# A change to a kernel

A Trainium2 kernel in raw Bass. Each change is traced through the code before it is run; then its result is given, and at the end why.

## The inputs

From the reference program:

~~~python
kernel_name = 'mk_gnn_resnorm_d4_gnn_r32_5c7e2c'
~~~

The reference program's inputs, by name, type and shape:

~~~text
x: float32 [3125, 96]
src: int32 [103125]
dst: int32 [103125]
edge_attr_96: float32 [103125, 96]
edge_weight: float32 [103125]
L0_gnn_weight: float32 [96, 96]
L0_gnn_bias: float32 [96]
L1_gnn_W1: float32 [96, 96]
L1_gnn_b1: float32 [96]
L1_gnn_W2: float32 [96, 96]
L1_gnn_b2: float32 [96]
L1_gnn_W3: float32 [96, 96]
L1_gnn_b3: float32 [96]
L2_gnn_W1: float32 [96, 96]
L2_gnn_b1: float32 [96]
L2_gnn_W2: float32 [96, 96]
L2_gnn_b2: float32 [96]
L2_gnn_gn1_w: float32 [96]
L2_gnn_gn1_b: float32 [96]
L2_gnn_gn1_a: float32 [96]
L2_gnn_gn2_w: float32 [96]
L2_gnn_gn2_b: float32 [96]
L2_gnn_gn2_a: float32 [96]
L3_gnn_Wq: float32 [96, 96]
L3_gnn_bq: float32 [96]
L3_gnn_Wk: float32 [96, 96]
L3_gnn_bk: float32 [96]
L3_gnn_We: float32 [96, 96]
L3_gnn_be: float32 [96]
L3_gnn_Wv: float32 [96, 96]
L3_gnn_bv: float32 [96]
~~~

## The kernel

This version passes the check below. Parts that the changes do not touch are left out, as marked.

~~~python
from contextlib import ExitStack
import numpy as np
import concourse.bass as bass
from concourse import mybir
F32 = mybir.dt.float32
BF16 = mybir.dt.bfloat16
I32 = mybir.dt.int32
ALU = mybir.AluOpType
ACT = mybir.ActivationFunctionType
AX = mybir.AxisListType
P = 128
HALF_P = P // 2
N = 3125
D = 96
E = 103125
HEADS = 8
HD = D // HEADS
NT = -(-N // P)
NPAD = NT * P
LAST = N - (NT - 1) * P
COLS = 3136
BANK = 512
# ... lines 23 to 25 left out
PB = 5
G = 8
NG = -(-E // (P * G))
ET = NG * G
EPAD = ET * P
# ... lines 31 to 36 left out
LANES = N // NT
# ... lines 38 to 43 left out
QPARTS = 3
Q_LANES = QPARTS * SPAN_Q
NQ = ET // Q4
SLOTS = 8
ROUNDS = NQ // SLOTS
ROWW = D + HEADS
# ... lines 50 to 52 left out
LN_EPS = 1e-5
# ... lines 54 to 56 left out
class Phase:
    def __init__(self, nc, stack, name):
        self.nc, self.stack, self.name, self.sems = nc, stack, name, []
        stack.callback(self.end)
    def end(self):
        self.nc.clear_and_free_semaphores(self.sems)
        self.nc.all_engine_barrier()
    def sb(self, name, shape, dt=F32):
        return self.stack.enter_context(self.nc.sbuf_tensor(f"{self.name}_{name}", shape, dt))
    def ps(self, name, shape):
        return self.stack.enter_context(self.nc.psum_tensor(f"{self.name}_{name}", shape, F32))
    def sem(self, name):
        self.sems.append(self.nc.alloc_semaphore(f"{self.name}_{name}"))
        return self.sems[-1]
# ... lines 71 to 86 left out
def reaches(step, n):
    return not isinstance(step, int) or step >= n
def later(i, s, n):
    return i + (s + n) // SLOTS, (s + n) % SLOTS
def build_adjacency(nc, key, w_cols, src_flat, dst_flat, key_dram, dstf_dram, adj):
    ctx = ExitStack()
    with ctx:
        mem = Phase(nc, ctx, "build_adjacency")
# ... lines 95 to 106 left out
        before = mem.sb("before", [P, P], BF16)
# ... lines 108 to 129 left out
        block = ctx.enter_context(nc.Block())
        @block.sync
        def _(sp):
# ... lines 133 to 138 left out
            def load(g, s):
                keys = key_dram[bass.ds(g * (G * P), G * P)].partition_broadcast(P)
                sp.dma_start(keyrow[:, s, :], keys).then_inc(row_landed[s], 16)
# ... lines 142 to 150 left out
        def _(act):
            act.wait_ge(zero_ready, 1)
            zeros = zero[:, :].unsqueeze(1).broadcast_to((P, 2, COLS))
            rows = adj[0:DUMP, :].rearrange("(t p c) two -> t p (c two)", p=P, c=COLS)
            with act.Fori(0, NT) as t:
                act.dma_start(rows[bass.ds(t, 1)].squeeze(0).rearrange("p (a c) -> p a c", a=2),
                              zeros).then_inc(zeroed, 16)
            act.dma_start(adj[DUMP:CELLS, :].rearrange("(p a) two -> p (a two)", p=P),
                          zero[:, 0:4 * G]).then_inc(zeroed, 16)
# ... lines 160 to 271 left out
def layer_norm_stats(nc, dve, act_mem, x, mean, sd, var_ready, sd_ready, n):
    st, dif, var = act_mem
# ... lines 274 to 291 left out
        last = nc.vector.tensor_scalar(out[:, t, :], x[:, t, :], mean[:, t:t + 1], sd[:, t:t + 1], ALU.subtract, ALU.mult)
    return last
def first_pass(nc, x_nm, adj, adj_count, adj_weight, x, agg):
    ctx = ExitStack()
    with ctx:
        mem = Phase(nc, ctx, "first_pass")
# ... lines 298 to 314 left out
        block = ctx.enter_context(nc.Block())
# ... lines 316 to 319 left out
        def _(sp):
            sp.dma_start(x[:], x_nm).then_inc(loaded, 16)
            def load(t, s):
                sp.dma_start(pair[:, s], rows[bass.ds(t, 1)].squeeze(0)).then_inc(pair_landed[s], 16)
            def store(t, s):
                sp.wait_ge(counts_ready, t + 1)
                sp.dma_start(count_rows[bass.ds(t, 1)].squeeze(0), count[:, s]).then_inc(stored[s], 16)
                sp.wait_ge(weights_ready, t + 1)
                sp.dma_start(weight_rows[bass.ds(t, 1)].squeeze(0), weight[:, s]).then_inc(stored[s], 16)
# ... lines 329 to 407 left out
    ctx = ExitStack()
    with ctx:
        mem = Phase(nc, ctx, "add_edges")
# ... lines 411 to 455 left out
        block = ctx.enter_context(nc.Block())
# ... lines 457 to 495 left out
        def _(pool):
            nc.gpsimd.iota(iota_i[:], pattern=[[1, PLACES]], base=0, channel_multiplier=0).then_inc(iota_ready, 1)
            for b in range(NT - 2):
                pool.wait_ge(converted, b + 1)
                nc.gpsimd.memset(strip[:, 0, :, slot(b)], 0.0).then_inc(cleared, 1)
                pool.wait_ge(weights_stored[b % SLOTS_B], 16 * (b // SLOTS_B + 1))
                nc.gpsimd.memset(strip[:, 1, :, slot(b)], 0.0).then_inc(cleared, 1)
# ... lines 503 to 711 left out
def graph_layers(nc, w_blocks, c_blocks, weights, rows, columns, kvq_w, kvq_b, kv_dram, q3_dram, ident, ci, x, eps, last_stored):
# ... lines 713 to 716 left out
    CHUNKS = NT // PB
    D3 = 3 * D
    ctx = ExitStack()
    with ctx:
        mem = Phase(nc, ctx, "graph_layers")
# ... lines 722 to 747 left out
        st = mem.sb("st", [P, 6])
        mv = mem.sb("mv", [P, 2])
        sd = mem.sb("sd", [P, 1])
# ... lines 751 to 788 left out
        var_ready = mem.sem("var_ready")
        sd_ready = mem.sem("sd_ready")
# ... lines 791 to 804 left out
        out_ready = mem.sem("out_ready")
# ... lines 806 to 818 left out
        block = ctx.enter_context(nc.Block())
        L = LANES
# ... lines 821 to 830 left out
        def chunk(c):
            return slice(PB * c, PB * (c + 1))
# ... lines 833 to 835 left out
        def _(sp):
            c_rows = c_blocks[:, L + 1, :].rearrange("b (t c) -> t b c", c=P)[:, :, 0:L]
            def load(j):
                if count_job(j):
                    n, s = c_index(j), c_index(j) % C_SLOTS
                    if n >= C_SLOTS:
                        before = n - C_SLOTS if n - C_SLOTS < NT else n - C_SLOTS + 3 * NT
                        sp.wait_ge(acc_done, before + 1)
                    sp.dma_start(c_tab[s][:].rearrange("p t c -> p (t c)"), c_blocks[j % NT]).then_inc(c_landed[s], 16)
                else:
                    n, s = w_index(j), w_index(j) % W_SLOTS
                    if n >= W_SLOTS:
                        sp.wait_ge(acc_done, j - W_SLOTS + 1)
                    sp.dma_start(w_tab[s][:].rearrange("p t c -> p (t c)"), w_blocks[j % NT]).then_inc(w_landed[s], 16)
# ... lines 850 to 895 left out
        def _(act):
# ... lines 897 to 910 left out
            def deviation(b):
                act.wait_ge(var_ready, b + 1)
                nc.scalar.activation(sd[:], mv[:, 1:2], ACT.Sqrt, bias=eps[:, 0:1]).then_inc(sd_ready, 1)
# ... lines 914 to 927 left out
            for k in range(PASSES):
# ... lines 929 to 958 left out
                if k > 3:
# ... lines 960 to 968 left out
                    for c in range(CHUNKS):
# ... lines 970 to 975 left out
                        else:
# ... lines 977 to 981 left out
                            for u in range(PB):
                                done = nc.scalar.activation(x[0:L, PB * c + u, :], y5[c % 2][0:L, u, :], ACT.Identity,
                                                            bias=shift5[0:L, u:u + 1], scale=sd5[0:L, u:u + 1])
# ... lines 985 to 990 left out
        def _(pe):
# ... lines 992 to 1041 left out
            for j in range(JOBS):
# ... lines 1043 to 1071 left out
                if b == NT - 1 and k > 3:
                    turned(j)
                    product(j)
                    def half(c):
# ... lines 1076 to 1113 left out
        def _(dve):
# ... lines 1115 to 1174 left out
            def normalise(j, n):
# ... lines 1176 to 1225 left out
            def stats(j):
                dve.wait_ge(prod_copied, j - 4 * NT + 1)
                nc.vector.bn_stats(gst[:, j % NT, :], feat[(j // NT) % 2][:, nodes(j % NT)])
# ... lines 1229 to 1258 left out
            def layer_out(c):
                a = y5[c % 2]
                dve.wait_ge(hT_turned, CHUNKS + c + 1)
                nc.vector.tensor_tensor(a[0:L], rows_of(c), x[0:L, chunk(c), :], ALU.add).then_inc(turn_read, 1)
# ... lines 1263 to 1331 left out
def first_layer_out(nc, ws, biases, ident, adj_weight, x, agg, w_deg, eps):
    ctx = ExitStack()
    with ctx:
        mem = Phase(nc, ctx, "first_layer_out")
# ... lines 1336 to 1338 left out
        bias = mem.sb("bias0", [P, D])
# ... lines 1340 to 1344 left out
        stats = (mem.sb("st", [P, NT, 6]), mem.sb("dif", [P, NT]), mem.sb("var", [P, NT]))
        mean = mem.sb("mean", [P, NT])
        sd = mem.sb("sd", [P, NT])
# ... lines 1348 to 1362 left out
        var_ready = mem.sem("var_ready")
        sd_ready = mem.sem("sd_ready")
        block = ctx.enter_context(nc.Block())
        @block.sync
        def _(sp):
            sp.dma_start(w0[:], ws).then_inc(loaded, 16)
            sp.dma_start(bias[:], biases.partition_broadcast(P)).then_inc(loaded, 16)
            blocks = adj_weight.rearrange("n c -> (n c)")[0:(NT - 1) * (P * COLS + P)].rearrange("(t m) -> t m", t=NT - 1)
            whole = blocks[:, 0:P * COLS].rearrange("t (p c) -> p t c", p=P)[:, :, 0:P]
            rest = adj_weight[N - LAST:N, N - LAST:N]
            sp.dma_start(loop[:, 0:NT - 1, :], whole).then_inc(loop_landed, 16)
            sp.dma_start(loop[0:LAST, NT - 1, 0:LAST], rest).then_inc(loop_landed, 16)
            sp.wait_ge(loop_ready, 1)
            sp.dma_start(whole, loop[:, 0:NT - 1, :]).then_inc(loop_stored, 16)
            sp.dma_start(rest, loop[0:LAST, NT - 1, 0:LAST]).then_inc(loop_stored, 16)
            sp.wait_ge(loop_stored, 32)
        @block.scalar
        def _(act):
            act.wait_ge(xT_ps, 1)
            nc.scalar.copy(xT[:], acc[0:D, 0:NPAD]).then_inc(xT_ready, 1)
            act.wait_ge(cj_max, 1)
            nc.scalar.activation(cj[:], cj[:], ACT.Sqrt).then_inc(cj_sqrt, 1)
            act.wait_ge(var_ready, 1)
            nc.scalar.activation(sd[:], stats[2][:], ACT.Sqrt, bias=eps[:, 0:1]).then_inc(sd_ready, 1)
# ... lines 1387 to 1440 left out
def convolutions(nc, adj_count, adj_weight, weights, rows, columns, ident, x, w_deg, eps):
    W_PASSES, C_PASSES = 3, 2
    SLOTS = PB
    NG_READY = NT // PB
    ctx = ExitStack()
    with ctx:
        mem = Phase(nc, ctx, "convolutions")
# ... lines 1448 to 1459 left out
        stats = (mem.sb("st2", [P, NT, 6]), mem.sb("dif2", [P, NT]), mem.sb("var2", [P, NT]))
        mean = mem.sb("mean2", [P, NT])
        sd = mem.sb("sd2", [P, NT])
# ... lines 1463 to 1483 left out
        turned_ps = mem.sem("turned_ps")
        turned_read = mem.sem("turned_read")
        var_ready = mem.sem("var_ready")
        sd_ready = mem.sem("sd_ready")
        block = ctx.enter_context(nc.Block())
# ... lines 1489 to 1491 left out
        def _(sp):
# ... lines 1493 to 1496 left out
            for k in range(8):
                sp.dma_start(cols[:, k:k + 1], columns[k].unsqueeze(1)).then_inc(loaded, 16)
            def load(k, i, j):
                tile = tables[k].rearrange("(t p) c -> t p c", p=P)[bass.ds(SLOTS * i + j, 1)].squeeze(0)
                sp.dma_start(table[:, j, 0:N], tile[:, 0:N]).then_inc(table_landed[j], 16)
# ... lines 1502 to 1509 left out
        def _(act):
            act.wait_ge(dis_max, 1)
            nc.scalar.activation(dis[:], dis[:], ACT.Sqrt).then_inc(dis_sqrt, 1)
            for k in range(PASSES):
                def hand_over(i):
                    act.wait_ge(g_ready, NG_READY * k + i + 1)
                    for j in range(SLOTS):
                        if not (k == 0 and isinstance(i, int)):
                            act.wait_ge(tiles_done, k * NT + SLOTS * i + j - SLOTS + 1)
                        nc.scalar.copy(lhs[j][:], g[:, bass.ds(SLOTS * i + j, 1), :].squeeze(1)).then_inc(lhs_ready, 1)
# ... lines 1520 to 1524 left out
                if k >= W_PASSES:
                    n = k - W_PASSES
                    act.wait_ge(gvar_ready, n + 1)
                    nc.scalar.activation(gs[:, 1:2], gs[:, 0:1], ACT.Sqrt, bias=eps[0:D, 1:2]).then_inc(gsd_ready, 1)
# ... lines 1529 to 1532 left out
                if k in (W_PASSES - 1, PASSES - 1):
                    act.wait_ge(var_ready, 1 if k < W_PASSES else 2)
                    nc.scalar.activation(sd[:], stats[2][:], ACT.Sqrt, bias=eps[:, 0:1]).then_inc(sd_ready, 1)
        @block.tensor
        def _(pe):
# ... lines 1538 to 1540 left out
            for k in range(PASSES):
                if products:
                    pe.wait_ge(product_read, min(products, W_PASSES))
                if turns:
                    pe.wait_ge(turned_read, turns)
# ... lines 1546 to 1568 left out
                if k == W_PASSES - 1:
# ... lines 1570 to 1573 left out
                    last.then_inc(turned_ps, 1)
                    turns += 1
                if k >= W_PASSES:
# ... lines 1577 to 1581 left out
                    last.then_inc(turned_ps, 1)
                    turns += 1
        @block.vector
        def _(dve):
# ... lines 1586 to 1592 left out
            dve.sem_inc(set_up, 1)
# ... lines 1594 to 1600 left out
            for k in range(PASSES):
                dve.wait_ge(sums_ready, k + 1)
                nc.vector.tensor_copy(agg[:, HALF:N], acc[0:D, HALF:N]).then_inc(agg_ready, 1)
                if k < W_PASSES:
# ... lines 1605 to 1629 left out
                    if k == W_PASSES - 1:
# ... lines 1631 to 1633 left out
                        dve.wait_ge(turned_ps, 1)
                        nc.vector.tensor_copy(xT[:], acc[0:D, 0:NPAD]).then_inc(turned_read, 1)
# ... lines 1636 to 1667 left out
                if n == 0:
                    nc.vector.tensor_copy(xT[:, 0:N], agg[:, 0:N])
                    dve.wait_ge(turned_ps, 2)
                    nc.vector.tensor_copy(by_bank(g), node_major(acc)).then_inc(turned_read, 1)
                    dve.drain()
                    dve.sem_inc(g_ready, NG_READY)
                else:
                    dve.wait_ge(turned_ps, 3)
                    nc.vector.tensor_copy(by_bank(tmp), node_major(acc)).then_inc(turned_read, 1)
# ... lines 1677 to 1681 left out
def examine_edges(nc, src_i, dst_i, dst_cols, src_cols, dst_flat, dstf_dram, key, dst_f, rel, minus_node, first_node, is_sorted, ident, eps):
    ctx = ExitStack()
    with ctx:
        mem = Phase(nc, ctx, "examine_edges")
# ... lines 1686 to 1709 left out
        block = ctx.enter_context(nc.Block())
        @block.sync
        def _(sp):
            sp.dma_start(dst_i[:], dst_cols).then_inc(loaded, 16)
            sp.dma_start(src_i[:], src_cols).then_inc(loaded, 16)
            sp.dma_start(fdst_i[:], dst_flat).then_inc(flat_loaded, 16)
            sp.wait_ge(flat_ready, 1)
            sp.dma_start(dstf_dram.rearrange("(p a) -> p a", p=P), fdst[:]).then_inc(flat_stored, 16)
            sp.wait_ge(flat_stored, 16)
        @block.gpsimd
        def _(pool):
            nc.gpsimd.iota(lane_i[:], pattern=[[1, 1]], base=0, channel_multiplier=1).then_inc(lane_ready, 1)
            nc.gpsimd.iota(block_i[:], pattern=[[LANES, NT + 2], [0, 2 * ROUND]], base=-LANES, channel_multiplier=0)
            nc.gpsimd.memset(ident[:], 0.0)
            pool.drain()
            nc.gpsimd.affine_select(out=ident[:], in_=ident[:], compare_op=ALU.not_equal, fill=1.0, base=0,
                                    pattern=[[-1, P]], channel_multiplier=1).then_inc(consts_ready, 1)
        @block.tensor
        def _(pe):
            pe.wait_ge(dst_ready, 1)
            nc.tensor.matmul(ps_first[:, 0:BANK], ones[0:1, :], dst_f[0:1, 0:BANK], start=True, stop=True)
            nc.tensor.matmul(ps_first[:, BANK:ET], ones[0:1, :], dst_f[0:1, BANK:ET], start=True, stop=True).then_inc(first_ps, 1)
            pe.wait_ge(outside_ready, 1)
            nc.tensor.matmul(ps_out[:], ones[:, 0:1], outside[:], start=True, stop=True).then_inc(out_ps, 1)
# ... lines 1734 to 1784 left out
def attention_tables(nc, kvq_w, kvq_b, kv_dram, q_dram, ident, x):
    ctx = ExitStack()
    with ctx:
        mem = Phase(nc, ctx, "attention_tables")
# ... lines 1789 to 1800 left out
        block = ctx.enter_context(nc.Block())
        H = 4 * BANK // P
        @block.sync
        def _(sp):
            sp.dma_start(wkvq[0:D, :], kvq_w).then_inc(loaded, 16)
            sp.dma_start(wkvq[D:D + 1, :], kvq_b).then_inc(loaded, 16)
            sp.wait_ge(ones_ready, 1)
            sp.dma_start(q_dram[NPAD:Q_ROWS, :], zero[:]).then_inc(tables_stored, 16)
            sp.wait_ge(kvq_read[0], NT // 2 + 1)
            sp.wait_ge(kvq_read[1], NT // 2)
            sp.dma_start(kv_dram.rearrange("(t p) c -> p t c", p=P), kvq[:, :, 0:2 * D]).then_inc(tables_stored, 16)
            sp.dma_start(q_dram[0:NPAD, :].rearrange("(t p) c -> p t c", p=P), kvq[:, :, 2 * D:3 * D]).then_inc(tables_stored, 16)
            sp.wait_ge(tables_stored, 48)
        @block.scalar
        def _(act):
            act.wait_ge(xT_ps, 1)
            nc.scalar.copy(xT[0:D, 0:H * P], acc[0:D, 0:H * P]).then_inc(xT_ready, 1)
            act.wait_ge(xT_ps, 2)
            nc.scalar.copy(xT[0:D, H * P:NPAD], acc[0:D, 0:NPAD - H * P]).then_inc(xT_ready, 1)
            for t in range(0, NT, 2):
                act.wait_ge(kvq_ps, t + 1)
                at = (t % 4) * BANK
                nc.scalar.copy(kvq[:, t, :], acc[:, at:at + 3 * D]).then_inc(kvq_read[0], 1)
        @block.tensor
        def _(pe):
# ... lines 1826 to 1835 left out
            for t in range(NT):
                if t >= 4:
                    pe.wait_ge(kvq_read[t % 2], t // 2 - 1)
                at = (t % 4) * BANK
                nc.tensor.matmul(acc[:, at:at + 3 * D], xT[:, t * P:(t + 1) * P], wkvq[:], start=True, stop=True).then_inc(kvq_ps, 1)
        @block.vector
        def _(dve):
            nc.vector.memset(zero[:], 0.0)
            nc.vector.memset(xT[D:D + 1, :], 1.0).then_inc(ones_ready, 1)
            for t in range(1, NT, 2):
# ... lines 1846 to 1852 stand in the diff
        iota_i = mem.sb("viota_i", [P, SPAN_Q], I32)
        iota = mem.sb("viota", [P, SPAN_Q])
        wes = mem.sb("vwe", [D + 1, D])
# ... lines 1856 to 1862 left out
        src4 = [mem.sb(f"vsrc4_{s}", [P, Q4], I32) for s in range(SLOTS)]
        kv = [mem.sb(f"vkv{s}", [P, Q4, 2 * D]) for s in range(SLOTS)]
        prod = mem.sb("vprod", [P, Q4, D])
# ... lines 1866 to 1875 stand in the diff
        one_ready = mem.sem("one_ready")
        edges_landed = [mem.sem(f"edges_landed{s}") for s in range(SLOTS)]
        src_ready = mem.sem("src_ready")
# ... lines 1879 to 1884 left out
        exp_ready = mem.sem("exp_ready")
        msg_ready = mem.sem("msg_ready")
        sums_ready = mem.sem("sums_ready")
# ... lines 1888 to 1895 stand in the diff
            sp.dma_start(wes[:], we).then_inc(loaded, 16)
            sp.wait_ge(ones_ready, 1)
            q3_rows = q3_dram.rearrange("n (k c) -> (n k) c", k=QPARTS)
            def load(i, s):
                q = SLOTS * i + s
                if reaches(q, SLOTS):
                    sp.wait_ge(far_ready, q - SLOTS + 1)
                    sp.wait_ge(eq_ready, q - SLOTS + 1)
                sp.dma_start(attr[0:D, s, :], attr_T[:, bass.ds(q * (Q4 * P), Q4 * P)]).then_inc(edges_landed[s], 16)
# ... lines 1905 to 1917 stand in the diff
            def gather(i, s):
                q = SLOTS * i + s
                pool.wait_ge(src_ready, q + 1)
                if reaches(q, SLOTS):
                    pool.wait_ge(msg_ready, q - SLOTS + 1)
                pool.sem_inc(past_waits, 1)
                for k in range(Q4):
                    nc.gpsimd.indirect_dma_start(
                        out=kv[s][:, k, :], out_offset=None, in_=kv_dram,
                        in_offset=bass.IndirectOffsetOnAxis(ap=src4[s][:, k:k + 1], axis=0)).then_inc(kv_landed[s], 16)
# ... lines 1928 to 1935 left out
        def _(act):
            def indices(i, s):
# ... lines 1938 to 1940 left out
                nc.scalar.activation(src4[s][:], src_i[:, bass.ds(q * Q4, Q4)], ACT.Copy).then_inc(src_ready, 1)
            def turned_hot(i, s):
                q = SLOTS * i + s
                act.wait_ge(edges_landed[s], 48 * (i + 1))
                nc.scalar.activation(far[s % 2][:], drow[:, s, :], ACT.Abs, bias=minus_node[0:Q_LANES, bass.ds(q, 1)]).then_inc(far_ready, 1)
                act.wait_ge(far_ready, q + 1)
                if reaches(q, SLOTS):
                    act.wait_ge(eq_ready, q - SLOTS + 1)
                nc.scalar.activation(hot_T[s][:].rearrange("p k e -> p (k e)"), far[s % 2][:], ACT.Relu, scale=-1.0,
                                     bias=one[0:Q_LANES]).then_inc(hot_T_ready, 1)
            def weigh(i, s):
                act.wait_ge(clip_ready, SLOTS * i + s + 1)
                nc.scalar.activation(msg[s][:, :, D:ROWW], score[:], ACT.Exp,
                                     scale=1.0 / float(np.sqrt(np.float32(HD)))).then_inc(exp_ready, 1)
            for s in range(SLOTS):
                indices(0, s)
            act.wait_ge(one_ready, 1)
            turned_hot(0, 0)
            turned_hot(0, 1)
            for s in range(SLOTS):
                weigh(0, s)
                indices(1, s)
                turned_hot(*later(0, s, 2))
            with act.Fori(1, ROUNDS - 1) as i:
                for s in range(SLOTS):
                    weigh(i, s)
                    indices(i + 1, s)
                    turned_hot(*later(i, s, 2))
            for s in range(SLOTS):
                weigh(ROUNDS - 1, s)
                if SLOTS * ROUNDS + s < NQ:
                    indices(ROUNDS, s)
                if SLOTS * (ROUNDS - 1) + s + 2 < NQ:
                    turned_hot(*later(ROUNDS - 1, s, 2))
            for s in range(NQ - SLOTS * ROUNDS):
                weigh(ROUNDS, s)
        @block.tensor
        def _(pe):
            pe.wait_ge(loaded, 16)
            def edges(i, s):
                q = SLOTS * i + s
                pe.wait_ge(edges_landed[s], 48 * (i + 1))
                pe.wait_ge(hot_T_ready, q + 1)
                if reaches(q, 2):
# ... lines 1985 to 1990 left out
            def add_up(i, s):
# ... lines 1992 to 1994 left out
                if reaches(q, 2):
                    pe.wait_ge(sums_added, q - 1)
# ... lines 1997 to 2022 stand in the diff
            nc.vector.memset(attr[D:D + 1, :, :], 1.0).then_inc(ones_ready, 1)
            nc.vector.memset(sums_T[:], 0.0)
# ... lines 2025 to 2027 left out
            def prepare(i, s):
                q = SLOTS * i + s
                if reaches(q, SLOTS):
                    dve.wait_ge(sums_ready, q - SLOTS + 1)
                nc.vector.tensor_tensor(hot[s][:], iota[:].unsqueeze(1).broadcast_to((P, Q4, SPAN_Q)),
                                        rel[:, bass.ds(q * Q4, Q4)].unsqueeze(2).broadcast_to((P, Q4, SPAN_Q)),
                                        ALU.is_equal).then_inc(hot_ready, 1)
            def attend(i, s):
# ... lines 2036 to 2042 left out
                nc.vector.reduce_sum(score[:].rearrange("p k h -> p (k h)"), prod[:].rearrange("p k (h c) -> p (k h) c", c=HD), axis=AX.X)
                dve.drain()
                nc.vector.tensor_scalar(score[:], score[:], CLIP, -CLIP, ALU.min, ALU.max).then_inc(clip_ready, 1)
            def weigh(i, s):
                dve.wait_ge(exp_ready, SLOTS * i + s + 1)
                nc.vector.tensor_tensor(msg[s][:, :, 0:D].rearrange("p k (h c) -> p k h c", c=HD),
                                        kv[s][:, :, D:2 * D].rearrange("p k (h c) -> p k h c", c=HD),
                                        msg[s][:, :, D:ROWW].unsqueeze(3).broadcast_to((P, Q4, HEADS, HD)),
                                        ALU.mult).then_inc(msg_ready, 1)
            def add(i, s):
                q = SLOTS * i + s
# ... lines 2054 to 2059 stand in the diff
                attend(0, s)
                prepare(*later(0, s, 2))
# ... lines 2062 to 2082 stand in the diff
        mem = Phase(nc, ctx, "attention_general")
        dstf = mem.sb("adstf", [P, ET])
        dst_off = mem.sb("adst_off", [P, ET])
        dump_i = mem.sb("adump_i", [P, 1], I32)
        dump = mem.sb("adump", [P, 1])
        before = mem.sb("abefore", [P, P])
        zero = mem.sb("azero", [P, 26 * ROWW])
# ... lines 2090 to 2125 left out
        block = ctx.enter_context(nc.Block())
        CLIP = 5.0 * float(np.sqrt(np.float32(HD)))
        @block.sync
        def _(sp):
            sp.dma_start(wes[:], we).then_inc(loaded, 16)
            sp.wait_ge(attr_ones, 1)
            def load(q, s, first=False):
                if not first:
                    sp.wait_ge(prep_ready, q - 1)
                    sp.wait_ge(e_ready, q - 1)
                sp.dma_start(attr[0:D, s, :], attr_T[:, bass.ds(q * (Q4 * P), Q4 * P)]).then_inc(edges_landed[s], 16)
                sp.dma_start(drow[:, s, :], dstf_dram[bass.ds(q * (Q4 * P), Q4 * P)].partition_broadcast(P)).then_inc(edges_landed[s], 16)
# ... lines 2138 to 2142 left out
            for k in range(Q4):
                sp.wait_ge(row_landed[k], 16 * NQ)
# ... lines 2145 to 2147 left out
        def _(pool):
# ... lines 2149 to 2165 left out
            def scatter(q, s, k):
# ... lines 2167 to 2170 left out
                pool.sem_inc(past_waits, 1)
# ... lines 2172 to 2175 left out
            def step(q, s, first=False):
                pool.wait_ge(prep_ready, q + 1)
                if not first:
                    pool.wait_ge(msg_ready, q - 1)
                pool.sem_inc(past_waits, 1)
                for k in range(Q4):
                    gather(q, s, k)
                    if not isinstance(q, int) or q > 0:
                        if k == 0:
                            pool.wait_ge(pay_ready, q)
                        scatter(q - 1, 1 - s, k)
# ... lines 2187 to 2191 left out
            pool.wait_ge(pay_ready, NQ)
# ... lines 2193 to 2195 left out
        def _(act):
# ... lines 2197 to 2199 left out
            def step(q, s, first=False):
                act.wait_ge(clip_ready, q + 1)
                nc.scalar.activation(msg[s][:, :, D:ROWW], score[:], ACT.Exp, scale=1.0 / float(np.sqrt(np.float32(HD)))).then_inc(exp_ready, 1)
                act.wait_ge(sums_ready, q + 1)
                if not first:
                    for k in range(Q4):
                        act.wait_ge(row_landed[k], 16 * (q - 1))
                nc.scalar.copy(pay[s][:], ps_m[s][:]).then_inc(pay_ready, 1)
# ... lines 2208 to 2300 left out
def attention_out(nc, total, x, eps, out):
    ctx = ExitStack()
    with ctx:
        mem = Phase(nc, ctx, "attention_out")
        stats = (mem.sb("st3", [P, NT, 6]), mem.sb("dif3", [P, NT]), mem.sb("var3", [P, NT]))
        mean = mem.sb("mean3", [P, NT])
        sd = mem.sb("sd3", [P, NT])
        z = mem.sb("z", [P, NT, HEADS])
        res = mem.sb("res", [P, NT, D])
        result = mem.sb("result", [P, NT, D])
        var_ready = mem.sem("var_ready")
        sd_ready = mem.sem("sd_ready")
        out_ready = mem.sem("out_ready")
        out_stored = mem.sem("out_stored")
        block = ctx.enter_context(nc.Block())
        @block.sync
        def _(sp):
            sp.wait_ge(out_ready, 1)
            sp.dma_start(out[0:(NT - 1) * P, :].rearrange("(t p) d -> p t d", p=P), result[:, 0:NT - 1, :]).then_inc(out_stored, 16)
            sp.dma_start(out[(NT - 1) * P:N, :], result[0:LAST, NT - 1, :]).then_inc(out_stored, 16)
            sp.wait_ge(out_stored, 32)
        @block.scalar
        def _(act):
            act.wait_ge(var_ready, 1)
            nc.scalar.activation(sd[:], stats[2][:], ACT.Sqrt, bias=eps[:, 0:1]).then_inc(sd_ready, 1)
        @block.vector
        def _(dve):
            nc.vector.tensor_scalar(z[:], total[:, :, D:ROWW], 1e-6, None, ALU.add)
            dve.drain()
            nc.vector.reciprocal(z[:], z[:])
            dve.drain()
            nc.vector.tensor_tensor(res[:].rearrange("p t (h c) -> p t h c", c=HD),
                                    total[:, :, 0:D].rearrange("p t (h c) -> p t h c", c=HD),
                                    z[:].unsqueeze(3).broadcast_to((P, NT, HEADS, HD)), ALU.mult)
            dve.drain()
# ... lines 2336 to 2413 stand in the diff
    adj = dram("adj", [CELLS, 2])
    adj_count = dram("adj_count", [NPAD, COLS])
    adj_weight = dram("adj_weight", [NPAD, COLS])
    key_dram = dram("key_dram", [EPAD])
    dstf_dram = dram("dstf_dram", [EPAD])
    kv_dram = dram("kv_dram", [NPAD, 2 * D])
    q_dram = dram("q_dram", [Q_ROWS, D])
    sums_dram = [dram(f"sums_dram{i}", [ACC_ROWS, ROWW]) for i in range(NACC)]
    q3_dram = nc.dram_tensor("q3_dram", [N + P, QPARTS * D], BF16).ap()
    w_blocks = dram("w_blocks", [NT, P, NT * LANES])
    c_blocks = nc.dram_tensor("c_blocks", [NT, P, NT * P], BF16).ap()
    columns = [a[f"L2_gnn_{k}"] for k in ("b1", "gn1_w", "gn1_b", "gn1_a", "b2", "gn2_w", "gn2_b", "gn2_a")]
    with (
        nc.sbuf_tensor("ident", [P, P], F32) as ident,
        nc.sbuf_tensor("eps", [P, 2], F32) as eps,
        nc.sbuf_tensor("src_i", [P, ET], I32) as src_i,
        nc.sbuf_tensor("dst_i", [P, ET], I32) as dst_i,
        nc.sbuf_tensor("rel", [P, ET], F32) as rel,
        nc.sbuf_tensor("minus_node", [P, NQ], F32) as minus_node,
        nc.sbuf_tensor("first_node", [1, NQ], I32) as first_node,
        nc.sbuf_tensor("is_sorted", [1, 1], I32) as is_sorted,
        nc.sbuf_tensor("key", [P, ET], F32) as key,
        nc.sbuf_tensor("dst_f", [P, ET], F32) as dst_f,
        nc.sbuf_tensor("ci", [P, NT], F32) as ci,
    ):
        examine_edges(nc, src_i, dst_i, a["dst_cols"], a["src_cols"], a["dst_flat"], dstf_dram, key, dst_f, rel, minus_node, first_node, is_sorted,
                      ident, eps)
        in_order = nc.values_load(is_sorted[0:1, 0:1], min_val=0, max_val=1)
        with nc.If(in_order == 1):
            with nc.sbuf_tensor("x", [P, NT, D], F32) as x:
                last_stored = nc.alloc_semaphore("last_stored")
                add_edges(nc, src_i, key, dst_f, a["w_cols"], a["x_lanes"], ident, ci, x, w_blocks, c_blocks, last_stored)
                graph_layers(nc, w_blocks, c_blocks,
# ... lines 2447 to 2456 stand in the diff
                nc.sbuf_tensor("x_all", [P, NT, D], F32) as x,
                nc.sbuf_tensor("w_deg", [P, NT], F32) as w_deg,
            ):
                with nc.sbuf_tensor("agg", [P, NPAD], F32) as agg:
                    first_pass(nc, a["x_nm"], adj, adj_count, adj_weight, x, agg)
                    first_layer_out(nc, a["L0_gnn_weight"], a["L0_gnn_bias"], ident, adj_weight, x, agg, w_deg, eps)
                convolutions(nc, adj_count, adj_weight,
                             [a[k] for k in ("L1_gnn_W1", "L1_gnn_W2", "L1_gnn_W3", "L2_gnn_W1", "L2_gnn_W2")],
                             [a[k] for k in ("L1_gnn_b1", "L1_gnn_b2", "L1_gnn_b3")], columns, ident, x, w_deg, eps)
                attention_tables(nc, a["kvq_w"], a["kvq_b"], kv_dram, q_dram, ident, x)
                with nc.sbuf_tensor("total_all", [P, NT, ROWW], F32) as total:
                    attention_general(nc, a["attr_T"], a["we"], src_i, dst_i, dstf_dram, kv_dram, q_dram, sums_dram, total)
                    attention_out(nc, total, x, eps, a["out"])
def kernel(**inputs):
# ... lines 2471 to 2506 left out
    result = run_bass_kernel_spmd(nc, [{f"in_{k}": v for k, v in arrays.items()}], core_ids=[0])
    return result.results[0]["out_x"]
~~~

## The check

Each version is built for the chip and then run in the instruction-level simulator with its race detector on. The run must end, and the outputs must be finite and agree with the reference within bounds. A version can fail by a data race, a semaphore race, a deadlock, NaN or inf, wrong values, a read of memory that it has not written, or a refusal by the build. The simulator fills memory that was never written with NaN and refuses most reads of bytes that still belong to an earlier tile.

## Change 1, to the kernel above

~~~diff
--- before.py
+++ after.py
@@ -1846,7 +1846,7 @@
                 dve.wait_ge(kvq_ps, t + 1)
                 at = (t % 4) * BANK
                 nc.vector.tensor_copy(kvq[:, t, :], acc[:, at:at + 3 * D]).then_inc(kvq_read[1], 1)
-def attention_windowed(nc, attr_T, we, src_i, rel, minus_node, first_node, dstf_dram, kv_dram, q3_dram, ident, total):
+def attention_windowed(nc, attr_T, we, src_i, rel, minus_node, first_node, dstf_dram, kv_dram, q3_dram, ident, x, eps, out):
     ctx = ExitStack()
     with ctx:
         mem = Phase(nc, ctx, "attention_windowed")
@@ -1866,10 +1866,16 @@
         score = mem.sb("vscore", [P, Q4, HEADS])
         msg = [mem.sb(f"vmsg{s}", [P, Q4, ROWW]) for s in range(SLOTS)]
         sums_T = mem.sb("sums_T", [ROWW, Q_ROWS])
+        z = mem.sb("z", [P, HEADS])
+        res = mem.sb("res", [P, D])
+        st = mem.sb("st", [P, 6])
+        mv = mem.sb("mv", [P, 2])
+        sd = mem.sb("sd", [P, 1])
+        result = mem.sb("result", [P, 2, D])
         ps_e = [mem.ps(f"vps_e{s}", [P, Q4, D]) for s in range(2)]
         ps_q = [mem.ps(f"vps_q{s}", [P, Q4, D]) for s in range(2)]
         ps_s = [mem.ps(f"vps_s{s}", [ROWW, SPAN_Q]) for s in range(2)]
-        ps_t = mem.ps("vps_t", [P, 2, BANK])
+        ps_o = mem.ps("vps_o", [P, BANK])
         loaded = mem.sem("loaded")
         iota_ready = mem.sem("iota_ready")
         ones_ready = mem.sem("ones_ready")
@@ -1888,8 +1894,12 @@
         sums_added = mem.sem("sums_added")
         turned_ps = mem.sem("turned_ps")
         turned_read = mem.sem("turned_read")
+        out_ready = mem.sem("out_ready")
+        out_stored = mem.sem("out_stored")
         past_waits = mem.sem("past_waits")
         block = ctx.enter_context(nc.Block())
+        L = LANES
+        HALF_SLOTS = SLOTS // 2
         CLIP = 5.0 * float(np.sqrt(np.float32(HD)))
         @block.sync
         def _(sp):
@@ -1905,13 +1915,22 @@
                 sp.dma_start(drow[:, s, :], dstf_dram[bass.ds(q * (Q4 * P), Q4 * P)].partition_broadcast(Q_LANES)).then_inc(edges_landed[s], 16)
                 at = sp.value_load(first_node[0:1, bass.ds(q, 1)], min_val=0, max_val=N)
                 sp.dma_start(q_rows[:, s, :], q3_rows[bass.ds(at * QPARTS, Q_LANES), :]).then_inc(edges_landed[s], 16)
-            for s in range(SLOTS):
-                load(0, s)
-            with sp.Fori(1, ROUNDS) as i:
+            def store(t, half):
+                sp.wait_ge(out_ready, t + 1)
+                sp.dma_start(out[bass.ds(t * L, L), :], result[0:L, half, :]).then_inc(out_stored, 16)
+            for i in range(3):
                 for s in range(SLOTS):
                     load(i, s)
+            with sp.Fori(0, (ROUNDS - 3) // 2) as h:
+                for half in range(2):
+                    store(2 * h + half, half)
+                    for s in range(SLOTS):
+                        load(2 * h + (half + 3), s)
             for s in range(NQ - SLOTS * ROUNDS):
                 load(ROUNDS, s)
+            for t in range(ROUNDS - 3, NT):
+                store(t, t % 2)
+            sp.wait_ge(out_stored, 16 * (NT + 2))
         @block.gpsimd
         def _(pool):
             nc.gpsimd.iota(iota_i[:], pattern=[[1, SPAN_Q]], base=0, channel_multiplier=0).then_inc(iota_ready, 1)
@@ -1997,26 +2016,29 @@
                 for k in range(Q4):
                     last = nc.tensor.matmul(ps_s[s % 2][:], msg[s][:, k, :], hot[s][:, k, :], start=k == 0, stop=k == Q4 - 1)
                 last.then_inc(sums_ready, 1)
+            def turn_sums(t, groups):
+                pe.wait_ge(sums_added, groups)
+                if reaches(t, 1):
+                    pe.wait_ge(turned_read, t)
+                nc.tensor.transpose(ps_o[0:L, 0:ROWW], sums_T[:, bass.ds(t * L, L)], ident[0:ROWW, 0:ROWW]).then_inc(turned_ps, 1)
             edges(0, 0)
             for s in range(SLOTS):
                 edges(*later(0, s, 1))
                 add_up(0, s)
-            with pe.Fori(1, ROUNDS) as i:
+            def round_of(i):
                 for s in range(SLOTS):
                     edges(*later(i, s, 1))
+                    if s == HALF_SLOTS + 1:
+                        turn_sums(i - 1, SLOTS * i + HALF_SLOTS)
                     add_up(i, s)
+            round_of(1)
+            with pe.Fori(2, ROUNDS) as i:
+                round_of(i)
             for s in range(NQ - SLOTS * ROUNDS):
                 if SLOTS * ROUNDS + s + 1 < NQ:
                     edges(ROUNDS, s + 1)
                 add_up(ROUNDS, s)
-            pe.wait_ge(sums_added, NQ)
-            for n, t in enumerate(range(0, NT, 4)):
-                if n >= 2:
-                    pe.wait_ge(turned_read, n - 1)
-                for u in range(t, min(t + 4, NT)):
-                    last = nc.tensor.transpose(ps_t[0:LANES, n % 2, (u - t) * ROWW:(u - t + 1) * ROWW], sums_T[:, u * LANES:(u + 1) * LANES],
-                                               ident[0:ROWW, 0:ROWW])
-                last.then_inc(turned_ps, 1)
+            turn_sums(NT - 1, NQ)
         @block.vector
         def _(dve):
             nc.vector.memset(one[:], 1.0).then_inc(one_ready, 1)
@@ -2054,6 +2076,30 @@
                 at = dve.value_load(first_node[0:1, bass.ds(q, 1)], min_val=0, max_val=N)
                 dve.wait_ge(sums_ready, q + 1)
                 nc.vector.tensor_tensor(sums_T[:, bass.ds(at, SPAN_Q)], sums_T[:, bass.ds(at, SPAN_Q)], ps_s[s % 2][:], ALU.add).then_inc(sums_added, 1)
+            def divide(t, half):
+                dve.wait_ge(turned_ps, t + 1)
+                nc.vector.tensor_scalar(z[0:L], ps_o[0:L, D:ROWW], 1e-6, None, ALU.add)
+                dve.drain()
+                nc.vector.reciprocal(z[0:L], z[0:L])
+                dve.drain()
+                nc.vector.tensor_tensor(res[0:L].rearrange("p (h c) -> p h c", c=HD), ps_o[0:L, 0:D].rearrange("p (h c) -> p h c", c=HD),
+                                        z[0:L].unsqueeze(2).broadcast_to((L, HEADS, HD)), ALU.mult).then_inc(turned_read, 1)
+            def add_own(t, half):
+                dve.wait_ge(turned_read, t + 1)
+                nc.vector.tensor_tensor(res[0:L], x[0:L, bass.ds(t, 1), :].squeeze(1), res[0:L], ALU.add)
+                dve.drain()
+                nc.vector.bn_stats(st[0:L], res[0:L])
+            def variance(t, half):
+                dve.drain()
+                nc.vector.bn_aggr(mv[0:L], st[0:L])
+                dve.drain()
+                nc.vector.tensor_scalar(sd[0:L], mv[0:L, 1:2], LN_EPS, -0.5, ALU.add, ALU.pow)
+            def normalise(t, half):
+                dve.drain()
+                dve.wait_ge(out_stored, 16 * (t + 1))
+                nc.vector.tensor_scalar(result[0:L, half, :], res[0:L], mv[0:L, 0:1], sd[0:L], ALU.subtract, ALU.mult).then_inc(out_ready, 1)
+            out_steps = (divide, add_own, variance, normalise)
+            dve.sem_inc(out_stored, 32)
             prepare(0, 0)
             prepare(0, 1)
             for s in range(SLOTS):
@@ -2062,21 +2108,24 @@
                 if s > 0:
                     add(0, s - 1)
                 weigh(0, s)
-            with dve.Fori(1, ROUNDS) as i:
+            def round_of(i, half):
                 for s in range(SLOTS):
                     attend(i, s)
                     prepare(*later(i, s, 2))
                     add(*later(i, s, -1))
                     weigh(i, s)
+                    if s >= HALF_SLOTS + 1:
+                        out_steps[s - HALF_SLOTS - 1](i - 1, half)
+            with dve.Fori(0, (ROUNDS - 1) // 2) as h:
+                for half in range(2):
+                    round_of(2 * h + (half + 1), half)
             for s in range(NQ - SLOTS * ROUNDS):
                 attend(ROUNDS, s)
                 add(*later(ROUNDS, s, -1))
                 weigh(ROUNDS, s)
             add(*later(ROUNDS, NQ - SLOTS * ROUNDS, -1))
-            for n, t in enumerate(range(0, NT, 4)):
-                m = min(4, NT - t)
-                dve.wait_ge(turned_ps, n + 1)
-                nc.vector.tensor_copy(total[0:LANES, t:t + m, :].rearrange("p t c -> p (t c)"), ps_t[0:LANES, n % 2, 0:m * ROWW]).then_inc(turned_read, 1)
+            for step in out_steps:
+                step(NT - 1, (NT - 1) % 2)
 def attention_general(nc, attr_T, we, src_i, dst_i, dstf_dram, kv_dram, q_dram, sums_dram, total):
     ctx = ExitStack()
     with ctx:
@@ -2336,78 +2385,6 @@
             nc.vector.tensor_tensor(x[:], x[:], res[:], ALU.add)
             dve.drain()
             layer_norm(nc, dve, stats, x, result, mean, sd, var_ready, sd_ready, 1).then_inc(out_ready, 1)
-def attention_out_lanes(nc, total, x, eps, out):
-    L = LANES
-    ctx = ExitStack()
-    with ctx:
-        mem = Phase(nc, ctx, "attention_out_lanes")
-        st = mem.sb("st", [P, NT, 6])
-        mean = mem.sb("mean", [P, NT])
-        dif = mem.sb("dif", [P, NT])
-        var = mem.sb("var", [P, NT])
-        sd = mem.sb("sd", [P, NT])
-        z = mem.sb("z", [P, NT, HEADS])
-        res = mem.sb("res", [P, NT, D])
-        result = mem.sb("result", [P, NT, D])
-        var_ready = mem.sem("var_ready")
-        sd_ready = mem.sem("sd_ready")
-        out_ready = mem.sem("out_ready")
-        out_stored = mem.sem("out_stored")
-        block = ctx.enter_context(nc.Block())
-        CHUNKS = NT // PB
-        def chunk(c):
-            return slice(PB * c, PB * (c + 1))
-        @block.sync
-        def _(sp):
-            for c in range(CHUNKS):
-                sp.wait_ge(out_ready, c + 1)
-                sp.dma_start(out[PB * c * L:PB * (c + 1) * L, :].rearrange("(t p) d -> p t d", p=L), result[0:L, chunk(c), :]).then_inc(out_stored, 16)
-            sp.wait_ge(out_stored, 16 * CHUNKS)
-        @block.scalar
-        def _(act):
-            for c in range(CHUNKS):
-                act.wait_ge(var_ready, c + 1)
-                nc.scalar.activation(sd[0:L, chunk(c)], var[0:L, chunk(c)], ACT.Sqrt, bias=eps[0:L, 0:1]).then_inc(sd_ready, 1)
-        @block.vector
-        def _(dve):
-            def stats(c):
-                s = chunk(c)
-                nc.vector.tensor_tensor(res[0:L, s, :].rearrange("p t (h c) -> p t h c", c=HD),
-                                        total[0:L, s, 0:D].rearrange("p t (h c) -> p t h c", c=HD),
-                                        z[0:L, s, :].unsqueeze(3).broadcast_to((L, PB, HEADS, HD)), ALU.mult)
-                dve.drain()
-                nc.vector.tensor_tensor(res[0:L, s, :], x[0:L, s, :], res[0:L, s, :], ALU.add)
-                dve.drain()
-                for t in range(PB * c, PB * (c + 1)):
-                    nc.vector.bn_stats(st[0:L, t, :], res[0:L, t, :])
-                dve.drain()
-                nc.vector.tensor_tensor(mean[0:L, s], st[0:L, s, 1], st[0:L, s, 4], ALU.add)
-                nc.vector.tensor_tensor(dif[0:L, s], st[0:L, s, 1], st[0:L, s, 4], ALU.subtract)
-                nc.vector.tensor_tensor(var[0:L, s], st[0:L, s, 2], st[0:L, s, 5], ALU.add)
-                dve.drain()
-                nc.vector.tensor_scalar(mean[0:L, s], mean[0:L, s], 0.5, None, ALU.mult)
-                nc.vector.tensor_tensor(dif[0:L, s], dif[0:L, s], dif[0:L, s], ALU.mult)
-                nc.vector.tensor_scalar(var[0:L, s], var[0:L, s], 1.0 / D, None, ALU.mult)
-                dve.drain()
-                nc.vector.scalar_tensor_tensor(var[0:L, s], dif[0:L, s], 0.25, var[0:L, s], ALU.mult, ALU.add).then_inc(var_ready, 1)
-            def normalise(c):
-                s = chunk(c)
-                dve.wait_ge(sd_ready, c + 1)
-                nc.vector.reciprocal(sd[0:L, s], sd[0:L, s])
-                dve.drain()
-                for t in range(PB * c, PB * (c + 1)):
-                    last = nc.vector.tensor_scalar(result[0:L, t, :], res[0:L, t, :], mean[0:L, t:t + 1], sd[0:L, t:t + 1],
-                                                   ALU.subtract, ALU.mult)
-                last.then_inc(out_ready, 1)
-            nc.vector.tensor_scalar(z[0:L], total[0:L, :, D:ROWW], 1e-6, None, ALU.add)
-            dve.drain()
-            nc.vector.reciprocal(z[0:L], z[0:L])
-            dve.drain()
-            stats(0)
-            for c in range(CHUNKS):
-                if c + 1 < CHUNKS:
-                    stats(c + 1)
-                normalise(c)
 def build(nc, a):
     def dram(name, shape):
         return nc.dram_tensor(name, shape, F32).ap()
@@ -2447,10 +2424,8 @@
                              [a[k] for k in ("L0_gnn_weight", "L1_gnn_W1", "L1_gnn_W2", "L1_gnn_W3", "L2_gnn_W1", "L2_gnn_W2")],
                              [a[k] for k in ("L0_gnn_bias", "L1_gnn_b1", "L1_gnn_b2", "L1_gnn_b3")], columns, a["kvq_w"], a["kvq_b"],
                              kv_dram, q3_dram, ident, ci, x, eps, last_stored)
-                with nc.sbuf_tensor("total", [P, NT, ROWW], F32) as total:
-                    attention_windowed(nc, a["attr_T"], a["we"], src_i, rel, minus_node, first_node, dstf_dram, kv_dram, q3_dram,
-                                       ident, total)
-                    attention_out_lanes(nc, total, x, eps, a["out"])
+                attention_windowed(nc, a["attr_T"], a["we"], src_i, rel, minus_node, first_node, dstf_dram, kv_dram, q3_dram,
+                                   ident, x, eps, a["out"])
         with nc.Else():
             build_adjacency(nc, key, a["w_cols"], a["src_flat"], a["dst_flat"], key_dram, dstf_dram, adj)
             with (
~~~

### Trace

1. The hunks, in order.
- Signature: `attention_windowed` takes `x, eps, out` in place of `total`.
- Buffers: adds `z`, `res`, `st`, `mv`, `sd` and `result[P, 2, D]`. The PSUM tensor `ps_t` (two banks) becomes `ps_o` (one).
- Semaphores and constants: adds `out_ready`, `out_stored`, `L = LANES` and `HALF_SLOTS = SLOTS // 2`.
- SP: loads for rounds 0 to 2 come first, then stores interleave with the loads of later rounds, and a tail of stores follows.
- PE: `turn_sums` runs inside each round at `s == HALF_SLOTS + 1`, and once more at the end.
- DVE steps: `divide`, `add_own`, `variance`, `normalise`, the tuple `out_steps`, and an initial `dve.sem_inc(out_stored, 32)`.
- DVE rounds: `round_of(i, half)` calls `out_steps` by slot. The copy into `total` goes, and the four steps run once at the end.
- `attention_out_lanes` is removed, and the call in `build` is changed to match.

2. Numbers. `NT` = ceil(3125/128) = 25 and `LANES` = 125. `NG` = ceil(103125/1024) = 101, so `ET` = 808. The line defining `Q4` is left out. The tail loop `range(NQ - SLOTS * ROUNDS)` and the pairing of `ROUNDS` with `NT` fit `Q4` = 4, which gives `NQ` = 202, `ROUNDS` = 25 and a tail of 2 groups. `SLOTS` = 8 is printed, so `HALF_SLOTS` = 4.

3. PSUM and operands. `ps_e`, `ps_q` and `ps_s` are two tensors each. With `Q4` = 4 an entry of `ps_e` holds 384 fp32, which fits one bank, so the six plus `ps_o` take 7 of 8 banks, where the old version took 8. Each new VectorE instruction takes at most one tensor from PSUM: `divide` multiplies `ps_o` by `z`, which is in SBUF. The Trainium skill's PSUM page says a second PSUM tensor input reads as zeros, and no instruction here has one. SBUF loses the 10,400 bytes per partition of `total` and gains under 2 KiB, so space closes.

4. Are the columns of `sums_T` complete when they are turned? For t = i - 1, PE waits `sums_added` for 8i + 4 groups, which is 4096(t + 1) + 2048 edges. On average 125(t + 1) nodes own 33 × 125 × (t + 1) = 4125(t + 1) edges. The margin is 2048 - 29(t + 1): 2019 edges at t = 0, 1671 at t = 12 and 1352 at t = 23. The last call waits for all 202. For roughly even degrees the columns are done. Groups added later start near node 186 at t = 0, against columns ending at 125, so the adds and the transposed read do not overlap on such data. The order test behind `is_sorted` is left out.

5. Can PE hang at `turn_sums`? In round 1 at s = 5, PE waits `sums_added` >= 12. DVE's `add(*later(i, s, -1))` adds group 11 at s = 4, and that needs `sums_ready` >= 12, given by `add_up(1, 3)`, which PE issued earlier. The wait `turned_read` >= t is skipped for t = 0 by `reaches(0, 1)`. In round 2 it is 1, given by `divide(0)` in DVE's round 1. DVE's `divide(0)` runs after `weigh(1, 5)` and waits `turned_ps` >= 1, which PE can supply by then. These waits close for rounds 1 and 2.

6. Is `res` safe across steps? `divide` ends with `.then_inc(turned_read, 1)`, and `add_own` waits for `turned_read` >= t + 1 before reading `res`. Drains stand between the sum and `bn_stats`, between `bn_stats` and `bn_aggr`, and before the `pow`. The read of `ps_o` by `divide` is finished before PE rewrites it, through `turned_read`.

7. Which step runs at which slot? The dispatch is `if s >= HALF_SLOTS + 1:` and then `out_steps[s - HALF_SLOTS - 1](i - 1, half)`. With `HALF_SLOTS` = 4:
- s = 5 gives index 0, `divide`.
- s = 6 gives index 1, `add_own`.
- s = 7 gives index 2, `variance`.
- Index 3, `normalise`, would need s = 8, and `for s in range(SLOTS)` stops at 7.

The tuple has four entries and the slots left are three. Is `normalise` called elsewhere? Only `for step in out_steps: step(NT - 1, (NT - 1) % 2)` calls it, after all rounds and the tail. Could a local `SLOTS` be larger? `later` and `ROUNDS` use the module's 8, and the printed lines of this function give no other value. With any even number of slots S, the range S/2 + 1 to S - 1 has S/2 - 1 entries, so four steps would need S = 10, which would break the group arithmetic of `later`.

8. What depends on `normalise`? It is the only place with `.then_inc(out_ready, 1)`. SP's `store(t, half)` begins with `sp.wait_ge(out_ready, t + 1)`. SP first loads rounds 0, 1 and 2, which are groups 0 to 23. The first trip, h = 0 and half = 0, calls `store(0, 0)`, which waits `out_ready` >= 1. DVE finishes round 1 with `divide(0)`, `add_own(0)` and `variance(0)`, and leaves `out_ready` at 0. Round 2 runs `divide` and `add_own` for t = 1, overwriting `res`.

9. Does anything release SP? SP stands before the loads of round 3, so group 24 never receives its `attr`, `drow` and `q_rows`. On PE, `edges` for q = 24 is called as `later(2, 7, 1)` and waits `edges_landed[0]` >= 48 × 4 = 192. Three rounds of three DMAs give 144. ScalarE's `turned_hot(3, 0)` waits for the same 192. DVE needs the products of group 24 in round 3, and its final `normalise`, the only source of `out_ready`, lies after round 24. The cycle is SP on DVE, DVE on PE, PE on SP. It depends on no timing and is met on every schedule.

10. Remaining places. The SP counts would otherwise close: 11 trips of two halves store t = 0 to 21 and load rounds 3 to 24, the tail stores t = 22 to 24, and the last wait is 16 × 27 = 432 = 32 + 25 × 16. The wait in `normalise`, `out_stored` >= 16(t + 1), shares one semaphore between two stores that may both be in flight. The Trainium skill's DMA page warns that partial completions of a later DMA can then fill an earlier count. That would be a possible semaphore race, but no in-loop `normalise` exists to reach it.

11. Weighing. The build has no evident reason to refuse, and rounds 1 and 2 run without a certain fault. The certain fault is the missing fourth step: `out_ready` never rises during the rounds and SP blocks at `store(0, 0)`. The shared `out_stored` ranks below it because it is not reached. The forecast is a deadlock.

Verdict before the run: it deadlocks (chance of passing: 2 in 100).

### Result

The version was refused by the build.

~~~text
AssertionError: a register-held lhsT / LDWEIGHTS address is not supported with float32 operands
  line 1996, in attention_windowed: @block.tensor
  line 2036, in _: round_of(i)
  line 2032, in round_of: turn_sums(i - 1, SLOTS * i + HALF_SLOTS)
  line 2023, in turn_sums: nc.tensor.transpose(ps_o[0:L, 0:ROWW], sums_T[:, bass.ds(t * L, L)], ident[0:ROWW, 0:ROWW]).then_inc(turned_ps, 1)
~~~

## Trying a fix

The refusal names the float32 `nc.tensor.transpose(...)` in `turn_sums`, reached through `round_of(i)`. Its input `sums_T[:, bass.ds(t * L, L)]` is the lhsT. Inside `pe.Fori(2, ROUNDS)`, `t` is `i - 1`, so its address is held in a register. The removed code used unrolled starts, `u * LANES`. A repair that keeps this input float32 must give PE a fixed address. VectorE owns `sums_T`, so it can copy 125 columns into a fixed tile. Steps 7 to 9 hold a second fault: slots 5, 6 and 7 never reach `normalise`, so `store(0, 0)` never passes. Running the copy at slot 4 and both last steps at slot 7 cures that. Step 10's shared `out_stored` then becomes live: store t - 1 can fill the count for store t - 2. The patch has SP finish one store before the next, and a separate semaphore replaces the initial 32.

~~~diff
--- before.py
+++ after.py
@@ -1873,4 +1873,5 @@
         sd = mem.sb("sd", [P, 1])
         result = mem.sb("result", [P, 2, D])
+        lane_sums = mem.sb("lane_sums", [ROWW, LANES])
         ps_e = [mem.ps(f"vps_e{s}", [P, Q4, D]) for s in range(2)]
         ps_q = [mem.ps(f"vps_q{s}", [P, Q4, D]) for s in range(2)]
@@ -1897,4 +1898,6 @@
         out_ready = mem.sem("out_ready")
         out_stored = mem.sem("out_stored")
+        lanes_ready = mem.sem("lanes_ready")
+        store_begun = mem.sem("store_begun")
         past_waits = mem.sem("past_waits")
         block = ctx.enter_context(nc.Block())
@@ -1918,4 +1921,6 @@
             def store(t, half):
                 sp.wait_ge(out_ready, t + 1)
+                sp.wait_ge(out_stored, 16 * t)
+                sp.sem_inc(store_begun, 1)
                 sp.dma_start(out[bass.ds(t * L, L), :], result[0:L, half, :]).then_inc(out_stored, 16)
             for i in range(3):
@@ -1931,5 +1936,5 @@
             for t in range(ROUNDS - 3, NT):
                 store(t, t % 2)
-            sp.wait_ge(out_stored, 16 * (NT + 2))
+            sp.wait_ge(out_stored, 16 * NT)
         @block.gpsimd
         def _(pool):
@@ -2017,9 +2022,9 @@
                     last = nc.tensor.matmul(ps_s[s % 2][:], msg[s][:, k, :], hot[s][:, k, :], start=k == 0, stop=k == Q4 - 1)
                 last.then_inc(sums_ready, 1)
-            def turn_sums(t, groups):
-                pe.wait_ge(sums_added, groups)
+            def turn_sums(t):
+                pe.wait_ge(lanes_ready, t + 1)
                 if reaches(t, 1):
                     pe.wait_ge(turned_read, t)
-                nc.tensor.transpose(ps_o[0:L, 0:ROWW], sums_T[:, bass.ds(t * L, L)], ident[0:ROWW, 0:ROWW]).then_inc(turned_ps, 1)
+                nc.tensor.transpose(ps_o[0:L, 0:ROWW], lane_sums[:], ident[0:ROWW, 0:ROWW]).then_inc(turned_ps, 1)
             edges(0, 0)
             for s in range(SLOTS):
@@ -2030,5 +2035,5 @@
                     edges(*later(i, s, 1))
                     if s == HALF_SLOTS + 1:
-                        turn_sums(i - 1, SLOTS * i + HALF_SLOTS)
+                        turn_sums(i - 1)
                     add_up(i, s)
             round_of(1)
@@ -2039,5 +2044,5 @@
                     edges(ROUNDS, s + 1)
                 add_up(ROUNDS, s)
-            turn_sums(NT - 1, NQ)
+            turn_sums(NT - 1)
         @block.vector
         def _(dve):
@@ -2077,4 +2082,7 @@
                 dve.wait_ge(sums_ready, q + 1)
                 nc.vector.tensor_tensor(sums_T[:, bass.ds(at, SPAN_Q)], sums_T[:, bass.ds(at, SPAN_Q)], ps_s[s % 2][:], ALU.add).then_inc(sums_added, 1)
+            def copy_lanes(t, half):
+                dve.drain()
+                nc.vector.tensor_copy(lane_sums[:], sums_T[:, bass.ds(t * L, L)]).then_inc(lanes_ready, 1)
             def divide(t, half):
                 dve.wait_ge(turned_ps, t + 1)
@@ -2090,15 +2098,13 @@
                 dve.drain()
                 nc.vector.bn_stats(st[0:L], res[0:L])
-            def variance(t, half):
+            def finish(t, half):
                 dve.drain()
                 nc.vector.bn_aggr(mv[0:L], st[0:L])
                 dve.drain()
                 nc.vector.tensor_scalar(sd[0:L], mv[0:L, 1:2], LN_EPS, -0.5, ALU.add, ALU.pow)
-            def normalise(t, half):
-                dve.drain()
-                dve.wait_ge(out_stored, 16 * (t + 1))
+                dve.drain()
+                dve.wait_ge(store_begun, t)
                 nc.vector.tensor_scalar(result[0:L, half, :], res[0:L], mv[0:L, 0:1], sd[0:L], ALU.subtract, ALU.mult).then_inc(out_ready, 1)
-            out_steps = (divide, add_own, variance, normalise)
-            dve.sem_inc(out_stored, 32)
+            out_steps = (copy_lanes, divide, add_own, finish)
             prepare(0, 0)
             prepare(0, 1)
@@ -2115,6 +2121,6 @@
                     add(*later(i, s, -1))
                     weigh(i, s)
-                    if s >= HALF_SLOTS + 1:
-                        out_steps[s - HALF_SLOTS - 1](i - 1, half)
+                    if s >= HALF_SLOTS:
+                        out_steps[s - HALF_SLOTS](i - 1, half)
             with dve.Fori(0, (ROUNDS - 1) // 2) as h:
                 for half in range(2):
~~~

PE now reads `lane_sums` at a fixed address. Slot 4 has added 8i + 4 groups before the copy, and `divide` of the previous t has already waited for PE's read. Slots 4 to 7 cover four steps, so `out_ready` rises once per round. Each store starts after the previous one landed, ending at 16 × 25 = 400. The tile adds 500 bytes per partition. Left-out lines and other register expressions remain a moderate risk; a pass is more likely than not. Chance of passing: 75 in 100.

The patched version was refused by the build.

~~~text
DOES NOT COMPILE: (TensorScalarPtr: I-20392)Source Kernel "kernel:"File "kernel.py",line 2104 [INTERNAL_ERROR] [NCC_IXCG864] ISA check failed
 6# 0x000055F022A9E59B in bin/walrus_driver
[cut]
~~~

### A second try, on top of the first

The first fault is gone: the message no longer names the float32 transpose, and another fault that it hid now shows. The back end's ISA check, NCC_IXCG864, refuses a `TensorScalarPtr` at line 2104; the report is cut after its stack frames. The old message puts the transpose at 2023. Counting on, the `ALU.pow` line stood at 2096, and the first patch put eight lines net before it, which gives 2104. It is `tensor_scalar(sd[0:L], mv[0:L, 1:2], LN_EPS, -0.5, ALU.add, ALU.pow)`, a line of change 1. The message names no operand; the `pow` is the likely one, since printed instructions with `ALU.add` or two operations stand unreported. The printed layer norms use ScalarE `ACT.Sqrt` with `eps`, then a VectorE reciprocal. The repair needs that pair, with semaphores both ways and one ScalarE call for each of the 25 values of t.

~~~diff
--- before.py
+++ after.py
@@ -1900,4 +1900,6 @@
         lanes_ready = mem.sem("lanes_ready")
         store_begun = mem.sem("store_begun")
+        var_ready = mem.sem("var_ready")
+        sd_ready = mem.sem("sd_ready")
         past_waits = mem.sem("past_waits")
         block = ctx.enter_context(nc.Block())
@@ -1964,4 +1966,7 @@
                     act.wait_ge(kv_landed[s], 16 * Q4 * i)
                 nc.scalar.activation(src4[s][:], src_i[:, bass.ds(q * Q4, Q4)], ACT.Copy).then_inc(src_ready, 1)
+            def deviation(t):
+                act.wait_ge(var_ready, t + 1)
+                nc.scalar.activation(sd[0:L], mv[0:L, 1:2], ACT.Sqrt, bias=eps[0:L, 0:1]).then_inc(sd_ready, 1)
             def turned_hot(i, s):
                 q = SLOTS * i + s
@@ -1991,4 +1996,5 @@
                     indices(i + 1, s)
                     turned_hot(*later(i, s, 2))
+                deviation(i - 1)
             for s in range(SLOTS):
                 weigh(ROUNDS - 1, s)
@@ -1997,6 +2003,8 @@
                 if SLOTS * (ROUNDS - 1) + s + 2 < NQ:
                     turned_hot(*later(ROUNDS - 1, s, 2))
+            deviation(ROUNDS - 2)
             for s in range(NQ - SLOTS * ROUNDS):
                 weigh(ROUNDS, s)
+            deviation(NT - 1)
         @block.tensor
         def _(pe):
@@ -2100,7 +2108,7 @@
             def finish(t, half):
                 dve.drain()
-                nc.vector.bn_aggr(mv[0:L], st[0:L])
-                dve.drain()
-                nc.vector.tensor_scalar(sd[0:L], mv[0:L, 1:2], LN_EPS, -0.5, ALU.add, ALU.pow)
+                nc.vector.bn_aggr(mv[0:L], st[0:L]).then_inc(var_ready, 1)
+                dve.wait_ge(sd_ready, t + 1)
+                nc.vector.reciprocal(sd[0:L], sd[0:L])
                 dve.drain()
                 dve.wait_ge(store_begun, t)
~~~

No printed `pow` remains, and the replacement uses forms already printed. ScalarE calls `deviation` for t = 0 to 22 in its loop, then 23 and 24: 25 calls against 25 `finish` calls. It waits only after its own work of slot 7, so VectorE's `weigh` at slot 7 is already served. The drain before `normalise` also covers the reciprocal. The risks are left-out waits and a further refusal, or a race, that the two refusals hid; a pass is still likely. Chance of passing: 79 in 100.

The patched version passed the check.

The pass bears out both refusals and clears the deadlock and the shared `out_stored`, though no run tested those hunks alone; nor did one isolate `ALU.pow`, and the patched version was not run on a chip. The patch cures the faults for the check. It gives up the overlap of two stores and the standard deviation held wholly on VectorE. Of the layer norms "The printed layer norms use" names, only the removed `attention_out_lanes` prints its reciprocal. No other place needs mending.

## Why change 1 failed

The TensorE page of the Trainium skill gives a transpose as `out = in.T @ identity` and a matmul as `lhsT.T @ rhs`, so the slice being turned is the stationary operand. The rule that a float32 one may not start at a register-held address comes from the message. Before change 1 a Python `range` gave that slice fixed starts, and `round_of(1)`, whose t is the integer 0, gets past that assertion.

The second rule comes from the back end's ISA check, which refuses the `tensor_scalar` with `ALU.add` and `ALU.pow`. Its message does not say which operand or operation it minds. Before the change the deviation was an `ACT.Sqrt` on ScalarE followed by a VectorE reciprocal, which the check accepts.

On a chip. The build refuses this version, so no program exists and nothing reaches a chip.

The trace in hindsight. Step 3 fell short: of the operands it tests only those of "Each new VectorE instruction", and of these only how many come from PSUM. The new PE operand was never asked about, though steps 4 and 5 pass over it, and step 6 passes over the `pow`. Step 11 then said "The build has no evident reason to refuse", which is false, so its forecast of a deadlock missed the result. Its clause "rounds 1 and 2 run without a certain fault" is false too, since the transpose of round 2 has the refused address. The printed code shows both changes: a slice start that moves from Python integers to a `Fori` value, and an `ALU.pow` where the removed lines used `ACT.Sqrt`.

The deadlock of steps 7 to 9 is read correctly from the code, but it was not run, because the build stops first. The patched version lacks it: `finish` joins the last two steps, and the four entries of `out_steps` fill slots 4 to 7. The shared count of step 10, also not run, is made safe there by a wait for the previous store before each new one. The counts in steps 4, 5 and 10 hold on recount.

To carry over. When a TensorE transpose or matmul moves from an unrolled Python loop into a `Fori`, check whether its stationary operand is float32 and starts at a register-held address, such as one taken from the loop value, since this build refuses that. Check as well each instruction whose operations the passing code did not use. In raw Bass a build refusal comes before any deadlock found in the same code, and can hide a second refusal.
